# A change to a kernel

A Trainium2 kernel in raw Bass. Each change is traced through the code before it is run; then its result is given, and at the end why.

## The inputs

From the reference program:

~~~python
kernel_name = 'mk_decoder_preln_d1_seqx_r4_1a9427'
~~~

The reference program's inputs, by name, type and shape:

~~~text
x: float32 [8, 112, 256]
ctx_1024: float32 [8, 375, 256]
mask_Bx1xSxS2_ik1: int32 [8, 1, 112, 375]
L0_attn_Wq: float32 [256, 256]
L0_attn_bq: float32 [256]
L0_attn_Wk: float32 [256, 256]
L0_attn_bk: float32 [256]
L0_attn_Wv: float32 [256, 256]
L0_attn_bv: float32 [256]
L0_attn_Wo: float32 [256, 256]
L0_attn_bo: float32 [256]
L0_xattn_Wq: float32 [16, 16]
L0_xattn_Wk: float32 [16, 16]
L0_xattn_Wv: float32 [16, 16]
L0_xattn_Wo: float32 [256, 256]
L0_xattn_bo: float32 [256]
L0_ffn_norm_w: float32 [256]
L0_ffn_Wg: float32 [8, 256]
L0_ffn_Wq: float32 [256, 256]
L0_ffn_Wk: float32 [8, 256, 256]
L0_ffn_Wv: float32 [8, 256, 256]
L0_ffn_Wf: float32 [8, 256, 256]
L0_ffn_gnorm_w: float32 [256]
L0_ffn_Wo: float32 [256, 256]
~~~

## The kernel

This version passes the check below. Parts that the changes do not touch are left out, as marked.

~~~python
import concourse.bass as bass
from concourse import mybir
from contextlib import ExitStack
NB, S, D, NK = 8, 112, 256, 375
KC, NC3 = 125, 3
NE, NT = 8, 21
NSLOT = NT * 128
WC = 2 * 768
C_ID, C_LE, C_LC, C_GT, C_LT, C_BD, C_BD2, C_HM, C_PR, C_SL, C_TH, C_CB = (
    0, 128, 256, 384, 512, 640, 768, 896, 904, 968, 989, 996)
C_CE = C_CB + 112
C_CL = C_CE + 8
C_SB = C_CL + 1
C_N = C_SB + NT
CAP = NB * S
class Queue:
    def __init__(self, sem):
        self.sem, self.n, self.items = sem, 0, []
    def put(self, fn, *waits, sig=True):
        self.items.append((fn, [w for w in waits if w is not None], sig))
        if sig:
            self.n += 1
            return (self.sem, self.n)
        return None
    def dma(self, fn, sem, *waits):
        sem[1] += 16
        self.items.append((fn, [w for w in waits if w is not None], sem[0]))
        return (sem[0], sem[1])
    def play(self, eng):
        seen = {}
        for fn, waits, sig in self.items:
            for s, v in waits:
                if seen.get(id(s), 0) < v:
                    eng.wait_ge(s, v)
# ... lines 35 to 40 left out
def decoder_kernel(nc, x, ctx, ctxT, mask, wself, wos_d, bself, wxq, wxk, wxv, wxo, rows, wg, wmoe, wq_moe, wo_moe,
                   consts, out):
    f32, bf16, i32 = mybir.dt.float32, mybir.dt.bfloat16, mybir.dt.int32
    ALU, ACT, AX = mybir.AluOpType, mybir.ActivationFunctionType, mybir.AxisListType
    X = AX.X
    root = ExitStack()
    with root:
        def sbuf(stack, name, shape, dt=f32):
            return stack.enter_context(nc.sbuf_tensor(name, shape, dt))
        def semaphore(name):
            return root.enter_context(nc.semaphore(name))
        PE, DVE, ACTE, POOL, SP = (Queue(semaphore(n)) for n in ("q_pe", "q_dve", "q_act", "q_pool", "q_sp"))
        dsem = lambda name: [semaphore(name), 0]
        T = {}
        def W(*key):
            return T.get(key)
        ps = root.enter_context(nc.psum_tensor("ps", [128, 8, 512], f32))
        bank_free = {7: None}
        cst = sbuf(root, "cst", [128, C_N])
        xbo = sbuf(root, "xbo", [S, NB, D])
        y = sbuf(root, "y", [S, NB, D])
        wm = sbuf(root, "wm", [128, NE * WC])
        wqm = sbuf(root, "wqm", [128, 2, 256])
        wom = sbuf(root, "wom", [128, 2, 256])
        rw_sb = sbuf(root, "rw_sb", [S, 5, 256])
        pb = sbuf(root, "pb", [S, NB, NE])
        pc = sbuf(root, "pc", [S, NB, NE])
        mb = sbuf(root, "mb", [S, NB, NE])
        mk = sbuf(root, "mk", [S, 2, NB, NE])
        jk = sbuf(root, "jk", [S, 2, NB, NE])
        rs = sbuf(root, "rs", [S, NB, 4])
        tv = sbuf(root, "tv", [S, 2, NB])
        cum = sbuf(root, "cum", [128, NB + 1, NE])
        idf = sbuf(root, "idf", [S, 2, NB])
        idu = sbuf(root, "idu", [S, 2, NB], i32)
        idg = sbuf(root, "idg", [128, NT], i32)
        e8 = sbuf(root, "e8", [128, 6, NE])
        th = sbuf(root, "th", [128, NE, 7])
        stt = sbuf(root, "stt", [128, NB, NE])
        etf = sbuf(root, "etf", [128, 2, NT, NE])
        etr = sbuf(root, "etr", [128, 2, NT])
        st = sbuf(root, "st", [S, NB, 3, 12])
        epow = sbuf(root, "epow", [S, 1])
        zer = sbuf(root, "zer", [128, 256])
        rwt_ = sbuf(root, "rwt", [S, 2, NB])
        idx_ = sbuf(root, "idx", [S, 2, NB], i32)
        segc_ = sbuf(root, "segc", [128, NT])
        eti_ = sbuf(root, "eti", [1, NT], i32)
        one_ = sbuf(root, "one_", [S, 128])
        one8 = sbuf(root, "one8", [128, NE])
        ident = cst[:, C_ID:C_ID + 128]
        x2 = xbo
        xs_d = nc.dram_tensor("xs_d", [NE * CAP, 256], f32)
        o_d = nc.dram_tensor("o_d", [NSLOT, 256], f32)
        att = ExitStack()
        ws = sbuf(att, "ws", [128, 3, 2, 256])
# ... lines 97 to 119 left out
        PR = 4
# ... lines 121 to 127 left out
        yT = sbuf(att, "yT", [128, 2, 2, S])
        sq = sbuf(att, "sq", [S, D])
        x1 = sbuf(att, "x1", [S, 2, D])
        def load(name, dst, src, q=SP, *waits):
            T[name] = q.dma(lambda e: e.dma_start(dst, src), dsem("l_" + name), *waits)
        xr = x.rearrange("b s d -> s b d")
        load("x0", xbo[:, 0:2, :], xr[:, 0:2, :])
# ... lines 135 to 143 left out
        def load_mask(b):
            T["mki", b] = SP.dma(lambda e: e.dma_start(mki[:, b % 2, :], mask[b, 0, :, :]), d_mk[b % 2], W("mkb", b - 2))
        def load_ctx(b):
            T["cx", b] = SP.dma(lambda e: e.dma_start(cx[:, b % 3, :, 0:D], cxr[b]), d_cx[b % 3], W("pv", "c", b - 3))
            T["cxT", b] = SP.dma(lambda e: e.dma_start(cxT[:, b % 3, :, :], ctxT[b].rearrange("(t p) k -> p t k", p=128)),
                                 d_ct[b % 3], W("st", "c", b - 3))
# ... lines 150 to 153 left out
        load("wxv", bdv[:, :], wxv)
        load("wxo", wxo_s[:, :, :], wxo.rearrange("g p n -> p g n"))
        load("wos", wos[:, :, :], wos_d.rearrange("g p n -> p g n"))
        load("wg", wg_s[:, :, :], wg.rearrange("(t p) n -> p t n", p=128))
        load("x", xbo[:, 2:NB, :], xr[:, 2:NB, :])
        load_mask(1)
        load_ctx(1)
        load_ctx(2)
        T["zer"] = POOL.put(lambda e: e.memset(zer[:, :], 0.0))
        zsem = dsem("zsem")
        def clear(i, *waits):
            T["zero"] = SP.dma(lambda e: e.dma_start(
                xs_d[1024 * i:1024 * i + 1024, :].rearrange("(a p) d -> p a d", p=128),
                zer[:, :].unsqueeze(1).to_broadcast([128, 8, 256])), zsem, T["zer"], *waits)
        later = [lambda *w, i=i: clear(i, *w) for i in range(CAP // 128)]
        later += [lambda *w: load("wqm", wqm[:, :, :], wq_moe.rearrange("(t p) n -> p t n", p=128), SP, *w),
                  lambda *w: load("wom", wom[:, :, :], wo_moe.rearrange("(t p) n -> p t n", p=128), SP, *w)]
        later += [lambda *w, i=i: load(f"wm{i}", wm[:, i * WC:(i + 1) * WC].rearrange("p (t n) -> p t n", t=2),
                                       wmoe[i].rearrange("(t p) n -> p t n", p=128), SP, *w) for i in range(NE)]
        ACTE.put(lambda e: e.preload_act_table_set("natural_log_exp_and_others"), sig=False)
        T["epow"] = POOL.put(lambda e: e.memset(epow[:, :], -0.5))
        T["one8"] = POOL.put(lambda e: e.memset(one8[:, :], 1.0))
        T["e5"] = POOL.put(lambda e: e.memset(e8[:, 5, 0:1], 0.0))
        T["ones"] = POOL.put(lambda e: e.memset(one_[:, :], 1.0))
        T["vpad"] = POOL.put(lambda e: e.memset(va[:, :, D:D + 16], 0.0))
        T["cpad"] = POOL.put(lambda e: e.memset(cx[:, :, :, D:D + 16], 0.0))
        def mm(o, l, r, start, stop, *waits, sig=False):
            return PE.put(lambda e: e.matmul(o, l, r, start=start, stop=stop), *waits, sig=sig)
        def tr(o, i, n, *waits, sig=False):
            return PE.put(lambda e: e.transpose(o, i, ident[0:n, 0:n]), *waits, sig=sig)
        def ln_stats(src, b, j, *waits):
            v = st[:, b, j, :]
            a = DVE.put(lambda e: e.bn_stats(v[:, 0:6], src), *waits)
            a = DVE.put(lambda e: e.bn_aggr(v[:, 6:8], v[:, 0:6]), a)
            a = POOL.put(lambda e: e.tensor_scalar(v[:, 8:9], v[:, 7:8], 1e-5, None, ALU.add), a, T["epow"])
            return POOL.put(lambda e: e.tensor_tensor(v[:, 9:10], v[:, 8:9], epow[:, :], ALU.pow), a)
        def ln_apply(dst, src, b, j, *waits):
            v = st[:, b, j, :]
            return DVE.put(lambda e: e.tensor_scalar(dst, src, v[:, 6:7], v[:, 9:10], ALU.subtract, ALU.mult), *waits)
        def xn_stats(kind, b):
            src = xbo[:, b, :] if kind == "s" else x1[:, b % 2, :]
            T["xn_stats", kind, b] = ln_stats(src, b, 0 if kind == "s" else 1, (T["x0"] if b < 2 else T["x"]) if kind == "s" else T["x1", b])
        def make_xn(kind, b):
# ... lines 197 to 203 left out
            else:
                T["x1b", b] = POOL.put(lambda e: e.tensor_tensor(x2[:, b, :], x1[:, b % 2, :], rw_sb[:, 2, :], ALU.add),
                                       T["x1", b], T["xn", "c", b])
        def transpose2(key, src, dst, b, *waits, free=None):
            for t in range(2):
                a = tr(ps[:, 7, S * t:S * t + S], src[:, 128 * t:128 * t + 128], S, bank_free[7], T["ident"], *waits,
                       sig=t == 1)
            T[key + "_tr", b] = a
            r = ACTE.put(lambda e: e.activation(dst.rearrange("p t n -> p (t n)"), ps[:, 7, 0:2 * S], ACT.Copy), a,
                         free)
            bank_free[7] = r
            return r
        def make_xnT(kind, b):
            j = 0 if kind == "s" else 1
            T["xnT", kind, b] = transpose2("xnT" + kind, xn[:, j, :], xnT[:, j, :, :], b,
                                           T["xn", kind, b], free=W("xnT_used", kind, b - 1))
# ... lines 220 to 239 left out
        def make_qz(kind, b):
            k = (0 if kind == "s" else 2) + b % 2
            hm = hms if kind == "s" else hmq
            for t in range(2):
                src = qk[:, b % 2, t, :] if kind == "s" else qx[:, t, :]
                q = DVE if b < 2 and t == 0 else POOL
                T["qz", kind, b, t] = q.put(lambda e, src=src, t=t: e.tensor_tensor(
                    qz[:, k, t, :, :], src.unsqueeze(1).to_broadcast([128, 8, S]), hm[:, :, :], ALU.mult),
                    T["qk" if kind == "s" else "qx", b], T["hms"], W("st", kind, b - 2))
        def cross_q(b):
            for t in range(2):
                a = mm(ps[:, 7, S * t:S * t + S], bdq[:, :], xnT[:, 1, t, :], True, True, bank_free[7],
                       T["xnT", "c", b], T["bdq"], sig=t == 1)
            T["xnT_used", "c", b] = a
            r = ACTE.put(lambda e: e.activation(qx[:, :, :].rearrange("p t n -> p (t n)"), ps[:, 7, 0:2 * S], ACT.Copy),
                         a, W("qz", "c", b - 1, 0), W("qz", "c", b - 1, 1))
            T["qx", b] = bank_free[7] = r
        def mask_bias(b):
            T["mkb", b] = DVE.put(lambda e: e.tensor_scalar(mkb[:, b, :], mki[:, b % 2, :], 0.0, 1e20,
                                                            ALU.is_equal, ALU.mult), T["mki", b])
            if b + 2 < NB:
                load_mask(b + 2)
        def inverse_sums(kind, b):
            k = 0 if kind == "s" else 1
            a = DVE.put(lambda e: e.reciprocal(sm[:, k, :], mx[:, b, k, 1, :]), T["P", kind, b])
            T["smx", kind, b] = DVE.put(lambda e: e.tensor_copy(
                smx[:, k, :, :], sm[:, k, :].unsqueeze(2).to_broadcast([S, 16, 32])), a, W("rT_p", kind, b - 1))
# ... lines 267 to 274 left out
        def normed(kind, b):
            k = 0 if kind == "s" else 1
            r = DVE.put(lambda e: e.tensor_tensor(
                onT[:, k, :, :].rearrange("p t n -> p (t n)"), ps[:, 5 + k, 0:4 * S],
                rT[:, k, :, :].rearrange("p t n -> p (t n)"), ALU.mult), T["rT", kind, b], T["pv", kind, b],
                W("op", kind, b - 1))
            T["onT", kind, b] = bank_free[5 + k] = r
        def out_proj(kind, b):
            k = 0 if kind == "s" else 1
            for g in range(4):
                w = wos[:, g, :] if kind == "s" else fo[:, g, :]
                a = mm(ps[0:S, 7, 0:256], onT[:, k, g, :], w, g == 0, g == 3, bank_free[7], T["onT", kind, b],
                       T["fo"], T["wos"], sig=g == 3)
            T["op", kind, b] = a
            if kind == "s":
                r = DVE.put(lambda e: e.tensor_tensor(x1[:, b % 2, :], ps[0:S, 7, 0:256], xbo[:, b, :], ALU.add), a,
                            T["xbo", b], W("x1b", b - 2))
                T["x1", b] = bank_free[7] = r
            else:
                T["x2", b] = bank_free[7] = DVE.put(lambda e: e.tensor_tensor(
                    x2[:, b, :], ps[0:S, 7, 0:256], x2[:, b, :], ALU.add), a, T["x1b", b])
        def ffn_stats(b):
            T["ffn_stats", b] = ln_stats(x2[:, b, :], b, 2, T["x2", b])
        def ffn_norm1(b):
            T["xh", b] = ln_apply(y[:, b, :], x2[:, b, :], b, 2, T["ffn_stats", b])
            v = st[:, b, 2, :]
            a = ACTE.put(lambda e: e.activation(sq[:, :], y[:, b, :], ACT.Square, accum_out=v[:, 10:11]), T["xh", b],
                         W("sq", b - 1))
            T["sq", b] = a
            a = POOL.put(lambda e: e.tensor_scalar(v[:, 8:9], v[:, 10:11], 1.0 / D, 1e-5, ALU.mult, ALU.add), a)
            T["rr", b] = POOL.put(lambda e: e.tensor_tensor(v[:, 11:12], v[:, 8:9], epow[:, :], ALU.pow), a)
        def ffn_norm2(b):
            v = st[:, b, 2, :]
            T["y", b] = DVE.put(lambda e: e.scalar_tensor_tensor(y[:, b, :], y[:, b, :], v[:, 11:12], rw_sb[:, 3, :],
                                                                 ALU.mult, ALU.mult), T["rr", b], T["xh", b])
        def ffn_yT(b):
            T["yT", b] = transpose2("yT", y[:, b, :], yT[:, b % 2, :, :], b, T["y", b], free=W("yT_used", b - 2))
        def ffn_logits(b):
            for t in range(2):
                a = mm(ps[0:S, 7, 0:NE], yT[:, b % 2, t, :], wg_s[:, t, :], t == 0, t == 1, bank_free[7], T["yT", b],
                       T["wg"], sig=t == 1)
            T["yT_used", b] = a
            c = DVE.put(lambda e: e.tensor_reduce(rs[:, b, 0:1], ps[0:S, 7, 0:NE], axis=X, op=ALU.max, negate=True), a)
            T["pb", b] = bank_free[7] = ACTE.put(lambda e: e.activation(
                pb[:, b, :], ps[0:S, 7, 0:NE], ACT.Exp, bias=rs[:, b, 0:1], accum_out=rs[:, b, 1:2]), c)
            chains["r"] += route(b)
        def seq(fn, *waits):
            return DVE.put(fn, (DVE.sem, DVE.n), *waits)
        xsem = dsem("xsem")
        prio = cst[0:S, C_PR:C_PR + NE]
        def route(b):
            p, q = pb[:, b, :], pc[:, b, :]
            rv = lambda k: rs[:, b, k:k + 1]
            def step(fn, *waits):
                T["route", b] = DVE.put(fn, W("route", b), *waits)
                return T["route", b]
            def best(k):
                return [lambda: step(lambda e: e.tensor_reduce(tv[:, k, b:b + 1], p, axis=X, op=ALU.max)),
                        lambda: step(lambda e: e.scalar_tensor_tensor(q, p, tv[:, k, b:b + 1], prio, ALU.is_equal,
                                                                     ALU.mult)),
                        lambda: step(lambda e: e.tensor_reduce(rv(3), q, axis=X, op=ALU.max)),
                        lambda: step(lambda e: e.tensor_scalar(mk[:, k, b, :], q, rv(3), None, ALU.is_equal))]
            def both():
                T["mb", b] = step(lambda e: e.tensor_tensor(mb[:, b, :], mk[:, 0, b, :], mk[:, 1, b, :], ALU.add))
            def count():
                mm(ps[0:S, 7, 0:NE], cst[0:S, C_LT:C_LT + S], mb[:, b, :], True, True, T["mb", b], bank_free[7])
                a = mm(ps[:, 7, NE:2 * NE], one_[:, :], mb[:, b, :], True, True, T["ones"], sig=True)
                T["q", b] = step(lambda e: e.tensor_tensor(q, ps[0:S, 7, 0:NE], cum[0:S, b, :], ALU.add), a)
                T["cum", b + 1] = bank_free[7] = DVE.put(lambda e: e.tensor_tensor(
                    cum[:, b + 1, :], cum[:, b, :], ps[:, 7, NE:2 * NE], ALU.add))
            def slot(k):
                T["slot", b] = DVE.put(lambda e: e.tensor_tensor_reduce(
                    jk[:, k, b, :], q, mk[:, k, b, :], 1.0, 0.0, ALU.mult, ALU.add, idf[:, k, b:b + 1]), T["q", b])
            def scatter():
                T["idx", b] = DVE.put(lambda e: e.tensor_copy(idu[:, :, b], idf[:, :, b]), T["slot", b])
                for k in range(2):
                    T["xs_all"] = POOL.dma(lambda e, k=k: e.indirect_dma_start(
                        out=xs_d.ap(), out_offset=bass.IndirectOffsetOnAxis(ap=idu[:, k, b:b + 1], axis=0),
                        in_=y[:, b, :], in_offset=None), xsem, T["idx", b], T["y", b], T["zero"])
            wait = lambda: None
            return [wait, lambda: step(lambda e: e.reciprocal(rv(2), rv(1)), T["pb", b]),
                    lambda: step(lambda e: e.tensor_scalar(p, p, rv(2), None, ALU.mult)), *best(0),
                    lambda: step(lambda e: e.scalar_tensor_tensor(p, mk[:, 0, b, :], -4.0, p, ALU.mult, ALU.add)),
                    *best(1), both, wait, wait, count, wait, lambda: slot(0), lambda: slot(1), scatter]
        units = []
        EB, PB = 3, 2
# ... lines 361 to 425 left out
        def prologue(b):
            return [lambda: xn_stats("s", b), lambda: make_xn("s", b), lambda: make_xnT("s", b), lambda: self_qk(b),
                    lambda: (make_qz("s", b), self_v(b))]
        def middle(b):
            return [lambda: (out_proj("s", b), xn_stats("c", b)), lambda: make_xn("c", b),
                    lambda: make_xnT("c", b), lambda: cross_q(b), lambda: make_qz("c", b)]
        def epilogue(b):
            return [lambda: (out_proj("c", b), ffn_stats(b)), lambda: ffn_norm1(b), lambda: ffn_norm2(b),
                    lambda: ffn_yT(b), lambda: ffn_logits(b)]
        def combine():
            T["bdq_p"] = mm(ps[:, 7, 0:128], wxq_s[:, :], wxk_s[:, :], True, True, T["wxq"], T["wxk"], bank_free[7],
                            sig=True)
            T["bdq"] = DVE.put(lambda e: e.scalar_tensor_tensor(bdq[:, :], ps[:, 7, 0:128], -0.0625, cst[:, C_BD:C_BD + 128],
                                                                ALU.mult, ALU.mult), T["bdq_p"])
            for k in range(2):
                for g in (2 * k, 2 * k + 1):
                    a = mm(ps[:, 6 + k, 256 * (g % 2):256 * (g % 2) + 256], bdv[:, :], wxo_s[:, g, :], True, True,
                           T["wxv"], T["wxo"], T["bdq"], sig=True)
                T["fo"] = bank_free[6 + k] = DVE.put(lambda e, k=k: e.tensor_copy(
                    fo[:, 2 * k:2 * k + 2, :].rearrange("p t n -> p (t n)"), ps[:, 6 + k, :]), a)
# ... lines 446 to 452 left out
            T["cum", 0] = DVE.put(lambda e: e.tensor_copy(cum[:, 0, :], cst[:, C_CE:C_CE + NE]), T["cst"])
# ... lines 454 to 468 left out
        TL, VL, SL, NL = 2, 3, 3, 4
        def side_step(n):
            ready = [k for k in "pme" if chains[k] and n - ran[k] >= (2 if n > 11 else 1)]
            if ready:
                k = min(ready, key=lambda k: ran[k])
                chains[k].pop(0)()
                ran[k] = n
        def route_step():
            if chains["r"]:
                chains["r"].pop(0)()
        def need(k, *key):
            while key not in T:
                chains[k].pop(0)()
        def ended(n, f=None):
            if 0 <= n < len(units):
                kind, b, g = units[n]
                if g == (3 if kind == "s" else 15):
                    if f:
                        f(kind, b)
                    return kind, b
            return None
        for n in range(len(units) + NL + 1):
# ... lines 491 to 513 left out
            ended(n - SL, spread_sums)
            route_step()
            side_step(n)
            if n % 3 == 2 and later:
                later.pop(0)(T["E", n])
        for k in "pme":
            while chains[k]:
                chains[k].pop(0)()
                for i in range(4):
                    route_step()
        done_att = (ACTE.sem, ACTE.n), (PE.sem, PE.n), (POOL.sem, POOL.n), (DVE.sem, DVE.n)
        att.close()
        G = lambda name, shape, dt=f32: sbuf(root, name, shape, dt)
        RX, RV = 3, 4
        xs = G("xs", [128, RX, 256])
        xsT = G("xsT", [128, RX, 256])
        kq = G("kq", [128, 2, 512])
        sg = G("sg", [128, 2, 512])
        vv = G("vv", [128, RV, 256])
        u = G("u", [128, 2, 768])
        fm = G("fm", [128, 2, 256])
        ss = G("ss", [128, 2, 256])
        mc = G("mc", [128, RV, 128])
        tcm = G("tcm", [128, 2, 128])
        trm = G("trm", [128, 2, 128])
        pl = G("pl", [128, NT + 1])
        fl = G("fl", [128, 2, NT + 1])
        dc = G("dc", [128, 2, 512])
        ed = G("ed", [128, 2, 256])
# ... lines 543 to 565 left out
        idx, rwt, segc, eti = idx_, rwt_, segc_, eti_
        seg3 = sbuf(root, "seg3", [128, NT, 64])
        seq(lambda e: e.tensor_tensor(e8[:, 0, :], cum[:, NB, :], cum[:, 0, :], ALU.subtract))
        seq(lambda e: e.tensor_tensor(th[:, :, :], e8[:, 0, :].unsqueeze(2).to_broadcast([128, NE, 7]),
                                      cst[:, C_TH:C_TH + 7].unsqueeze(1).to_broadcast([128, NE, 7]), ALU.is_gt))
        seq(lambda e: e.tensor_reduce(e8[:, 1, :], th[:, :, :], axis=X, op=ALU.add))
        seq(lambda e: e.tensor_tensor_scan(e8[:, 3, :], one8[:, :], e8[:, 1, :], 0.0, ALU.mult, ALU.add), T["one8"])
        seq(lambda e: e.tensor_tensor(e8[:, 3, :], e8[:, 3, :], e8[:, 1, :], ALU.subtract))
        seq(lambda e: e.tensor_scalar(e8[:, 3, :], e8[:, 3, :], 128.0, None, ALU.mult))
        T["dl"] = seq(lambda e: e.tensor_tensor(e8[:, 4, :], e8[:, 3, :], cum[:, 0, :], ALU.subtract))
        seq(lambda e: e.tensor_tensor(e8[:, 5, 1:NE], e8[:, 4, 0:NE - 1], e8[:, 4, 1:NE], ALU.subtract), T["e5"])
        seq(lambda e: e.tensor_tensor(etf[:, 0, :, :], cst[:, C_SB:C_SB + NT].unsqueeze(2).to_broadcast([128, NT, NE]),
                                      e8[:, 3, :].unsqueeze(1).to_broadcast([128, NT, NE]), ALU.is_ge))
        seq(lambda e: e.tensor_tensor(etf[:, 1, :, :], etf[:, 0, :, :],
                                      e8[:, 5, :].unsqueeze(1).to_broadcast([128, NT, NE]), ALU.mult))
        seq(lambda e: e.tensor_reduce(etr[:, :, :], etf[:, :, :, :], axis=X, op=ALU.add))
        seq(lambda e: e.tensor_tensor(etr[:, 1, :], etr[:, 1, :], cst[:, C_SL:C_SL + NT], ALU.add))
        T["idg"] = seq(lambda e: e.tensor_scalar(idg[:, :], etr[:, 1, :], cst[:, C_CL:C_CL + 1], None, ALU.min))
        T["eti"] = DVE.put(lambda e: e.tensor_scalar(eti[:, :], etr[0:1, 0, :], float(WC), -float(WC), ALU.mult, ALU.add))
        seq(lambda e: e.tensor_tensor(stt[:, :, :], cum[:, 0:NB, :], e8[:, 4, :].unsqueeze(1).to_broadcast([128, NB, NE]),
                                      ALU.add))
        seq(lambda e: e.tensor_tensor(
            seg3[:, :, :], cst[:, C_SL:C_SL + NT].unsqueeze(2).to_broadcast([128, NT, 64]),
            stt[:, :, :].rearrange("p b n -> p (b n)").unsqueeze(1).to_broadcast([128, NT, 64]), ALU.is_ge), *done_att)
        T["segc"] = seq(lambda e: e.tensor_reduce(segc[:, :], seg3[:, :, :], axis=X, op=ALU.add))
        def token_slots():
            seq(lambda e: e.tensor_tensor(jk[:, :, :, :].rearrange("p k b n -> p (k b) n"),
# ... lines 593 to 596 left out
            T["idx"] = seq(lambda e: e.tensor_tensor(idx[:, :, :], idf[:, :, :], rwt[:, :, :], ALU.add))
# ... lines 598 to 604 left out
        v2 = lambda a: a.rearrange("p (h n) -> p h n", h=2)
        d_xs = [dsem(f"d_xs{i}") for i in range(RX)]
        def bankw(k):
            return bank_free.get(k)
        def g_load(t):
            T["xs", t] = POOL.dma(lambda e: e.indirect_dma_start(
                out=xs[:, t % RX, :], out_offset=None, in_=xs_d.ap(),
                in_offset=bass.IndirectOffsetOnAxis(ap=idg[:, t:t + 1], axis=0)), d_xs[t % RX],
                T["xs_all"], W("xsT_p", t - RX), T["z1"], T["idg"])
        def g_x(t):
            for i in range(2):
                a = tr(ps[:, 4, 128 * i:128 * i + 128], xs[:, t % RX, 128 * i:128 * i + 128], 128, T["xs", t],
                       bankw(4), sig=i == 1)
            T["xsT_p", t] = a
            T["xsT", t] = bank_free[4] = ACTE.put(lambda e: e.activation(xsT[:, t % 2, :], ps[:, 4, 0:256], ACT.Copy),
                                                  a, W("proj", t - 2), T["z1"])
            if t + RX < NT:
                g_load(t + RX)
        def g_proj(t):
            def dyn(o, i, lo, n, start, stop):
                def f(e):
                    off = e.snap(regs[t], min_val=0, max_val=(NE - 1) * WC)
                    return e.matmul(o, xsT[:, t % 2, 128 * i:128 * i + 128],
                                    wm[:, bass.ds(off + (i * 768 + lo), n)], start=start, stop=stop)
                return f
            for i in range(2):
                PE.put(dyn(ps[:, t % 2, 0:256], i, 0, 256, i == 0, i == 1), bankw(t % 2), T["xsT", t],
                       *(T[f"wm{n}"] for n in range(NE)), sig=False)
            for i in range(2):
                a = mm(ps[:, t % 2, 256:512], xsT[:, t % 2, 128 * i:128 * i + 128], wqm[:, i, :], i == 0, i == 1,
                       T["wqm"], sig=i == 1)
            T["pkq", t] = a
            for i in range(2):
                a = PE.put(dyn(ps[:, 2, 0:512], i, 256, 512, i == 0, i == 1), bankw(2), sig=i == 1)
            T["proj", t] = a
        def g_softplus(t):
            r = t % 2
            ACTE.put(lambda e: e.activation(u[:, r, 0:512], ps[:, r, :], ACT.Abs), T["pkq", t], W("g8", t - 2),
                     T["z1"], T["g_all"])
            a = ACTE.put(lambda e: e.activation(u[:, r, 512:768], ps[:, 2, 256:512], ACT.Abs), T["proj", t])
            T["vv", t] = ACTE.put(lambda e: e.activation(vv[:, t % RV, :], ps[:, 2, 0:256], ACT.Copy),
                                  W("ov", t - RV), W("h_p", t - RV))
            a = ACTE.put(lambda e: e.activation(u[:, r, :], u[:, r, :], ACT.Exp, scale=-1.0), a)
            T["u", t] = ACTE.put(lambda e: e.activation(u[:, r, :], u[:, r, :], ACT.Ln, bias=1.0), a)
        def g_logsig(t):
            r = t % 2
            T["ls", t] = DVE.put(lambda e: e.scalar_tensor_tensor(sg[:, r, :], ps[:, r, :], 0.0, u[:, r, 0:512],
                                                                  ALU.min, ALU.subtract), T["u", t], W("kq", t - 2),
                                 T["z1"])
            T["g8", t] = bank_free[2] = DVE.put(lambda e: e.scalar_tensor_tensor(
                fm[:, r, :], ps[:, 2, 256:512], 0.0, u[:, r, 512:768], ALU.min, ALU.subtract), T["vv", t],
                W("G", t - 2), W("ss0", t - 2))
        def g_sig(t):
            r = t % 2
            T["sg", t] = ACTE.put(lambda e: e.activation(sg[:, r, :], sg[:, r, :], ACT.Exp), T["ls", t])
            c = T["ss0", t] = ACTE.put(lambda e: e.activation(ss[:, r, :], fm[:, r, :], ACT.Exp, scale=0.125),
                                       T["g8", t], W("si", t - 2), W("srem", t - 2))
            T["ss", t] = POOL.put(lambda e: e.tensor_scalar(ss[:, r, :], ss[:, r, :], -1.0, 1.0, ALU.mult, ALU.add), c)
        def g_kq(t):
            r = t % 2
            T["kq", t] = bank_free[r] = DVE.put(lambda e: e.tensor_tensor(kq[:, r, :], ps[:, r, :], sg[:, r, :],
                                                                         ALU.mult), T["sg", t],
                                                W("kqT_p", t - 2), W("h_p", t - 2))
        def g_mask(t):
            r = t % 2
            a = tr(ps[:, 7, 0:128], segc[:, t:t + 1].to_broadcast([128, 128]), 128, T["segc"], bankw(7), sig=True)
            row, col = ps[:, 7, 0:128], segc[:, t:t + 1]
            DVE.put(lambda e: e.scalar_tensor_tensor(mc[:, t % RV, :], row, col, le, ALU.is_equal, ALU.mult), a,
                    W("G", t - RV), W("am", t - RV), W("tm", t - RV), T["z1"])
            DVE.put(lambda e: e.scalar_tensor_tensor(tcm[:, r, :], row, col, lc, ALU.is_equal, ALU.mult), W("G", t - 2))
            T["msk", t] = DVE.put(lambda e: e.scalar_tensor_tensor(trm[:, r, :], row, col, gt, ALU.is_equal, ALU.mult))
            c = T["pl", t] = bank_free[7] = DVE.put(lambda e: e.tensor_copy(pl[:, t + 1:t + 2], ps[:, 7, 127:128]),
                                                    T["z5"])
            DVE.put(lambda e: e.tensor_tensor(fl[:, 0, t:t + 1], col, pl[:, t:t + 1], ALU.is_equal), T["pl", t - 1], c)
            T["fl", t] = DVE.put(lambda e: e.tensor_tensor(fl[:, 1, t:t + 1], col, pl[:, t + 1:t + 2], ALU.is_equal))
        def g_kqT(t):
            r = t % 2
            for i in range(4):
                a = tr(ps[:, 3, 128 * i:128 * i + 128], kq[:, r, 128 * i:128 * i + 128], 128, T["kq", t], bankw(3),
                       sig=i == 3)
            T["kqT_p", t] = a
            c = ACTE.put(lambda e: e.activation(qT[:, r, :, :].rearrange("p a n -> p (a n)"), ps[:, 3, 256:512],
                                                ACT.Copy), a, W("p2", t - 2), W("at", t - 2))
            for hb in range(2):
                c = ACTE.put(lambda e, hb=hb: e.activation(
                    ktz[64 * hb:64 * hb + 64, r, hb:4:2, :], v2(ps[64 * hb:64 * hb + 64, 3, 0:256]), ACT.Copy))
            T["kqT", t] = bank_free[3] = c
        def g_decay(t):
            r = t % 2
            mm(ps[:, 4, 0:256], tcm[:, r, :], fm[:, r, :], True, True, T["msk", t], T["g8", t], bankw(4))
            a = mm(ps[:, 4, 256:512], mc[:, t % RV, :], fm[:, r, :], True, True, sig=True)
            b = mm(ps[:, 5, 0:256], trm[:, r, :], fm[:, r, :], True, True, bankw(5), sig=True)
# ... lines 697 to 809 left out
            T["od", t] = SP.dma(lambda e: e.dma_start(o_d[128 * t:128 * t + 128, :], oo[:, r, :]), osem[r], c)
# ... lines 811 to 830 left out
        def f_gather(b):
            for k in range(2):
                T["ga", b] = POOL.dma(lambda e, k=k: e.indirect_dma_start(
                    out=fin[:, b % 4, k, :], out_offset=None, in_=o_d.ap(),
                    in_offset=bass.IndirectOffsetOnAxis(ap=idx[:, k, b:b + 1], axis=0)), gsem[b % 4],
                    T["od", NT - 1], T["od", NT - 2], T["idx"], W("fs", b - 4))
# ... lines 837 to 854 left out
        def f_out(b):
            k0 = 2 + b % 2
            for i in range(2):
                a = mm(ps[0:S, k0, 0:256], fT[:, b % 2, i, :], wom[:, i, :], i == 0, i == 1, T["fT", b], T["wom"],
                       bankw(k0), sig=i == 1)
            T["fo2", b] = a
            c = bank_free[k0] = DVE.put(lambda e: e.tensor_tensor(x2[:, b, :], x2[:, b, :], ps[0:S, k0, 0:256],
                                                                  ALU.add), a)
            T["done"] = SP.dma(lambda e: e.dma_start(out[b], x2[:, b, :]), d_out, c)
        for n in range(NB + 3):
            for f, b in ((f_gather, n), (f_sum, n - 1), (f_norm, n - 2), (f_out, n - 3)):
                if 0 <= b < NB:
                    f(b)
        SP.put(lambda e: e.nop(), T["done"], T["zero"], T["xs_all"], T["od", NT - 1], T["od", NT - 2], sig=False)
        blk = root.enter_context(nc.Block())
        @blk.sync
        def _(e):
            SP.play(e)
        @blk.tensor
        def _(e):
            regs.extend(e.alloc_register(f"expert{t}") for t in range(NT))
            PE.play(e)
        @blk.vector
        def _(e):
            DVE.play(e)
        @blk.scalar
        def _(e):
            ACTE.play(e)
        @blk.gpsimd
        def _(e):
            POOL.play(e)
def constants():
# ... lines 887 to 895 left out
    c[:, C_BD2:C_BD2 + 128] = j // 64 == i // 64
    c[:, C_HM:C_HM + 8] = j // 16 == np.arange(8)[None, :]
    c[:, C_PR:C_PR + 64] = 8 - np.arange(64)[None, :] % 8
    c[:, C_SL:C_SL + 21] = 128 * np.arange(21)[None, :] + j
    c[:, C_TH:C_TH + 7] = 128 * np.arange(7)[None, :]
    c[:, C_CB:C_CB + 112] = np.where(i[:, 0:112] > j, -1e30, 0.0)
    c[:, C_CE:C_CE + 8] = CAP * np.arange(8)[None, :]
    c[:, C_SB:C_SB + 21] = 128 * np.arange(21)[None, :]
    c[:, C_CL] = NE * CAP - 128 + np.arange(128)
    return c
def kernel(**inputs):
    import numpy as np
    import concourse.bacc as bacc
    from concourse.bass_utils import run_bass_kernel_spmd
    g = {k: np.asarray(v) for k, v in inputs.items()}
    c = np.ascontiguousarray
    ffn = np.concatenate([g["L0_ffn_Wk"].transpose(0, 2, 1), g["L0_ffn_Wv"].transpose(0, 2, 1),
                          g["L0_ffn_Wf"].transpose(0, 2, 1)], axis=2)
    def head_rows(w):
        r = np.zeros((4, 4, 32, 256), w.dtype)
        r[:, :, 0:16, :] = w.reshape(4, 4, 16, 256)
        return r.reshape(4, 128, 256)
    wxv = np.zeros((128, 128), g["L0_xattn_Wv"].dtype)
    for j in range(0, 128, 32):
        wxv[j:j + 16, j:j + 16] = g["L0_xattn_Wv"]
    arrays = {
        "x": g["x"], "ctx": g["ctx_1024"], "ctxT": g["ctx_1024"].transpose(0, 2, 1), "mask": g["mask_Bx1xSxS2_ik1"],
        "wself": np.stack([g["L0_attn_Wq"], g["L0_attn_Wk"], g["L0_attn_Wv"]]),
        "wos": head_rows(g["L0_attn_Wo"]),
        "bself": np.stack([g["L0_attn_bq"][0:128], g["L0_attn_bq"][128:], g["L0_attn_bk"][0:128],
                           g["L0_attn_bk"][128:]], axis=1),
        "wxq": np.tile(g["L0_xattn_Wq"], (1, 8)), "wxk": np.tile(g["L0_xattn_Wk"], (1, 8)),
        "wxv": wxv, "wxo": head_rows(g["L0_xattn_Wo"].T),
        "rows": np.concatenate([g["L0_attn_bv"], g["L0_attn_bo"], g["L0_xattn_bo"], g["L0_ffn_norm_w"],
                                g["L0_ffn_gnorm_w"]]),
        "wg": g["L0_ffn_Wg"].T, "wmoe": ffn, "wq_moe": g["L0_ffn_Wq"].T, "wo_moe": g["L0_ffn_Wo"].T,
        "consts": constants(),
    }
    arrays = {"in_" + k: c(v) for k, v in arrays.items()}
    nc = bacc.Bacc("TRN2", target_bir_lowering=False, num_devices=1)
    args = [nc.dram_tensor(k, a.shape, mybir.dt.from_np(a.dtype), kind="ExternalInput").ap() for k, a in arrays.items()]
    args.append(nc.dram_tensor("out0", (NB, S, D), mybir.dt.float32, kind="ExternalOutput").ap())
    decoder_kernel(nc, *args)
    r = run_bass_kernel_spmd(nc, [arrays], core_ids=[0])
    return r.results[0]["out0"]
~~~

## The check

Each version is built for the chip and then run in the instruction-level simulator with its race detector on. The run must end, and the outputs must be finite and agree with the reference within bounds. A version can fail by a data race, a semaphore race, a deadlock, NaN or inf, wrong values, a read of memory that it has not written, or a refusal by the build. The simulator fills memory that was never written with NaN and refuses most reads of bytes that still belong to an earlier tile.

## Change 1, to the kernel above

~~~diff
--- before.py
+++ after.py
@@ -9,8 +9,7 @@
 C_ID, C_LE, C_LC, C_GT, C_LT, C_BD, C_BD2, C_HM, C_PR, C_SL, C_TH, C_CB = (
     0, 128, 256, 384, 512, 640, 768, 896, 904, 968, 989, 996)
 C_CE = C_CB + 112
-C_CL = C_CE + 8
-C_SB = C_CL + 1
+C_SB = C_CE + 8
 C_N = C_SB + NT
 CAP = NB * S
 class Queue:
@@ -58,7 +57,7 @@
         bank_free = {7: None}
         cst = sbuf(root, "cst", [128, C_N])
         xbo = sbuf(root, "xbo", [S, NB, D])
-        y = sbuf(root, "y", [S, NB, D])
+        y = sbuf(root, "y", [S, 3, 2 * D])
         wm = sbuf(root, "wm", [128, NE * WC])
         wqm = sbuf(root, "wqm", [128, 2, 256])
         wom = sbuf(root, "wom", [128, 2, 256])
@@ -74,14 +73,14 @@
         idf = sbuf(root, "idf", [S, 2, NB])
         idu = sbuf(root, "idu", [S, 2, NB], i32)
         idg = sbuf(root, "idg", [128, NT], i32)
-        e8 = sbuf(root, "e8", [128, 6, NE])
+        e8 = sbuf(root, "e8", [128, 7, NE])
         th = sbuf(root, "th", [128, NE, 7])
         stt = sbuf(root, "stt", [128, NB, NE])
-        etf = sbuf(root, "etf", [128, 2, NT, NE])
-        etr = sbuf(root, "etr", [128, 2, NT])
+        etf = sbuf(root, "etf", [128, 3, NT, NE])
+        etr = sbuf(root, "etr", [128, 3, NT])
         st = sbuf(root, "st", [S, NB, 3, 12])
         epow = sbuf(root, "epow", [S, 1])
-        zer = sbuf(root, "zer", [128, 256])
+        zer = sbuf(root, "zer", [1, 2 * D])
         rwt_ = sbuf(root, "rwt", [S, 2, NB])
         idx_ = sbuf(root, "idx", [S, 2, NB], i32)
         segc_ = sbuf(root, "segc", [128, NT])
@@ -90,7 +89,7 @@
         one8 = sbuf(root, "one8", [128, NE])
         ident = cst[:, C_ID:C_ID + 128]
         x2 = xbo
-        xs_d = nc.dram_tensor("xs_d", [NE * CAP, 256], f32)
+        xs_d = nc.dram_tensor("xs_d", [NE * CAP + 1, 2 * D], f32)
         o_d = nc.dram_tensor("o_d", [NSLOT, 256], f32)
         att = ExitStack()
         ws = sbuf(att, "ws", [128, 3, 2, 256])
@@ -161,13 +160,9 @@
         load_ctx(2)
         T["zer"] = POOL.put(lambda e: e.memset(zer[:, :], 0.0))
         zsem = dsem("zsem")
-        def clear(i, *waits):
-            T["zero"] = SP.dma(lambda e: e.dma_start(
-                xs_d[1024 * i:1024 * i + 1024, :].rearrange("(a p) d -> p a d", p=128),
-                zer[:, :].unsqueeze(1).to_broadcast([128, 8, 256])), zsem, T["zer"], *waits)
-        later = [lambda *w, i=i: clear(i, *w) for i in range(CAP // 128)]
-        later += [lambda *w: load("wqm", wqm[:, :, :], wq_moe.rearrange("(t p) n -> p t n", p=128), SP, *w),
-                  lambda *w: load("wom", wom[:, :, :], wo_moe.rearrange("(t p) n -> p t n", p=128), SP, *w)]
+        T["zero"] = SP.dma(lambda e: e.dma_start(xs_d[NE * CAP:NE * CAP + 1, :], zer[:, :]), zsem, T["zer"])
+        load("wqm", wqm[:, :, :], wq_moe.rearrange("(t p) n -> p t n", p=128))
+        later = [lambda *w: load("wom", wom[:, :, :], wo_moe.rearrange("(t p) n -> p t n", p=128), SP, *w)]
         later += [lambda *w, i=i: load(f"wm{i}", wm[:, i * WC:(i + 1) * WC].rearrange("p (t n) -> p t n", t=2),
                                        wmoe[i].rearrange("(t p) n -> p t n", p=128), SP, *w) for i in range(NE)]
         ACTE.put(lambda e: e.preload_act_table_set("natural_log_exp_and_others"), sig=False)
@@ -296,31 +291,46 @@
         def ffn_stats(b):
             T["ffn_stats", b] = ln_stats(x2[:, b, :], b, 2, T["x2", b])
         def ffn_norm1(b):
-            T["xh", b] = ln_apply(y[:, b, :], x2[:, b, :], b, 2, T["ffn_stats", b])
+            T["xh", b] = ln_apply(y[:, b % 3, 0:D], x2[:, b, :], b, 2, T["ffn_stats", b], W("sc", b - 3))
             v = st[:, b, 2, :]
-            a = ACTE.put(lambda e: e.activation(sq[:, :], y[:, b, :], ACT.Square, accum_out=v[:, 10:11]), T["xh", b],
-                         W("sq", b - 1))
+            a = ACTE.put(lambda e: e.activation(sq[:, :], y[:, b % 3, 0:D], ACT.Square, accum_out=v[:, 10:11]), T["xh", b],
+                         W("q", b - 1))
             T["sq", b] = a
             a = POOL.put(lambda e: e.tensor_scalar(v[:, 8:9], v[:, 10:11], 1.0 / D, 1e-5, ALU.mult, ALU.add), a)
             T["rr", b] = POOL.put(lambda e: e.tensor_tensor(v[:, 11:12], v[:, 8:9], epow[:, :], ALU.pow), a)
         def ffn_norm2(b):
             v = st[:, b, 2, :]
-            T["y", b] = DVE.put(lambda e: e.scalar_tensor_tensor(y[:, b, :], y[:, b, :], v[:, 11:12], rw_sb[:, 3, :],
+            T["y", b] = DVE.put(lambda e: e.scalar_tensor_tensor(y[:, b % 3, 0:D], y[:, b % 3, 0:D], v[:, 11:12], rw_sb[:, 3, :],
                                                                  ALU.mult, ALU.mult), T["rr", b], T["xh", b])
         def ffn_yT(b):
-            T["yT", b] = transpose2("yT", y[:, b, :], yT[:, b % 2, :, :], b, T["y", b], free=W("yT_used", b - 2))
+            T["yT", b] = transpose2("yT", y[:, b % 3, 0:D], yT[:, b % 2, :, :], b, T["y", b], free=W("yT_used", b - 2))
         def ffn_logits(b):
             for t in range(2):
                 a = mm(ps[0:S, 7, 0:NE], yT[:, b % 2, t, :], wg_s[:, t, :], t == 0, t == 1, bank_free[7], T["yT", b],
                        T["wg"], sig=t == 1)
-            T["yT_used", b] = a
+            for t in range(2):
+                T["yT_used", b] = mm(ps[0:S, 7, 256:512], yT[:, b % 2, t, :], wqm[:, t, :], t == 0, t == 1, T["wqm"],
+                                     sig=t == 1)
             c = DVE.put(lambda e: e.tensor_reduce(rs[:, b, 0:1], ps[0:S, 7, 0:NE], axis=X, op=ALU.max, negate=True), a)
-            T["pb", b] = bank_free[7] = ACTE.put(lambda e: e.activation(
+            T["pb", b] = ACTE.put(lambda e: e.activation(
                 pb[:, b, :], ps[0:S, 7, 0:NE], ACT.Exp, bias=rs[:, b, 0:1], accum_out=rs[:, b, 1:2]), c)
+            bank_free[7] = ACTE.put(lambda e: e.activation(y[:, b % 3, D:2 * D], ps[0:S, 7, 256:512], ACT.Copy),
+                                    T["yT_used", b])
+            a = ACTE.put(lambda e: e.activation(sq[:, :], ps[0:S, 7, 256:512], ACT.Abs), W("sq", b), W("q", b - 1))
+            bank_free[7] = a
+            a = ACTE.put(lambda e: e.activation(sq[:, :], sq[:, :], ACT.Exp, scale=-1.0), a)
+            T["q1", b] = ACTE.put(lambda e: e.activation(sq[:, :], sq[:, :], ACT.Ln, bias=1.0), a)
             chains["r"] += route(b)
+        def ffn_q1(b):
+            a = DVE.put(lambda e: e.scalar_tensor_tensor(sq[:, :], y[:, b % 3, D:2 * D], 0.0, sq[:, :], ALU.min,
+                                                         ALU.subtract), T["q1", b])
+            T["q2", b] = ACTE.put(lambda e: e.activation(sq[:, :], sq[:, :], ACT.Exp), a)
+        def ffn_q2(b):
+            T["q", b] = DVE.put(lambda e: e.tensor_tensor(y[:, b % 3, D:2 * D], y[:, b % 3, D:2 * D], sq[:, :],
+                                                          ALU.mult), T["q2", b])
         def seq(fn, *waits):
             return DVE.put(fn, (DVE.sem, DVE.n), *waits)
-        xsem = dsem("xsem")
+        xsem = [dsem(f"xsem{i}") for i in range(3)]
         prio = cst[0:S, C_PR:C_PR + NE]
         def route(b):
             p, q = pb[:, b, :], pc[:, b, :]
@@ -348,9 +358,9 @@
             def scatter():
                 T["idx", b] = DVE.put(lambda e: e.tensor_copy(idu[:, :, b], idf[:, :, b]), T["slot", b])
                 for k in range(2):
-                    T["xs_all"] = POOL.dma(lambda e, k=k: e.indirect_dma_start(
+                    T["sc", b] = POOL.dma(lambda e, k=k: e.indirect_dma_start(
                         out=xs_d.ap(), out_offset=bass.IndirectOffsetOnAxis(ap=idu[:, k, b:b + 1], axis=0),
-                        in_=y[:, b, :], in_offset=None), xsem, T["idx", b], T["y", b], T["zero"])
+                        in_=y[:, b % 3, :], in_offset=None), xsem[b % 3], T["idx", b], T["y", b], T["q", b])
             wait = lambda: None
             return [wait, lambda: step(lambda e: e.reciprocal(rv(2), rv(1)), T["pb", b]),
                     lambda: step(lambda e: e.tensor_scalar(p, p, rv(2), None, ALU.mult)), *best(0),
@@ -431,7 +441,7 @@
                     lambda: make_xnT("c", b), lambda: cross_q(b), lambda: make_qz("c", b)]
         def epilogue(b):
             return [lambda: (out_proj("c", b), ffn_stats(b)), lambda: ffn_norm1(b), lambda: ffn_norm2(b),
-                    lambda: ffn_yT(b), lambda: ffn_logits(b)]
+                    lambda: ffn_yT(b), lambda: ffn_logits(b), lambda: ffn_q1(b), lambda: ffn_q2(b)]
         def combine():
             T["bdq_p"] = mm(ps[:, 7, 0:128], wxq_s[:, :], wxk_s[:, :], True, True, T["wxq"], T["wxk"], bank_free[7],
                             sig=True)
@@ -524,13 +534,13 @@
         done_att = (ACTE.sem, ACTE.n), (PE.sem, PE.n), (POOL.sem, POOL.n), (DVE.sem, DVE.n)
         att.close()
         G = lambda name, shape, dt=f32: sbuf(root, name, shape, dt)
-        RX, RV = 3, 4
-        xs = G("xs", [128, RX, 256])
+        RX, RV = 4, 4
+        xs = G("xs", [128, RX, 512])
         xsT = G("xsT", [128, RX, 256])
-        kq = G("kq", [128, 2, 512])
-        sg = G("sg", [128, 2, 512])
+        kq = G("kq", [128, 2, 256])
+        sg = G("sg", [128, 2, 256])
         vv = G("vv", [128, RV, 256])
-        u = G("u", [128, 2, 768])
+        u = G("u", [128, 2, 512])
         fm = G("fm", [128, 2, 256])
         ss = G("ss", [128, 2, 256])
         mc = G("mc", [128, RV, 128])
@@ -574,13 +584,17 @@
         seq(lambda e: e.tensor_scalar(e8[:, 3, :], e8[:, 3, :], 128.0, None, ALU.mult))
         T["dl"] = seq(lambda e: e.tensor_tensor(e8[:, 4, :], e8[:, 3, :], cum[:, 0, :], ALU.subtract))
         seq(lambda e: e.tensor_tensor(e8[:, 5, 1:NE], e8[:, 4, 0:NE - 1], e8[:, 4, 1:NE], ALU.subtract), T["e5"])
+        DVE.put(lambda e: e.tensor_copy(e8[:, 6, 0:1], cum[:, NB, 0:1]))
+        DVE.put(lambda e: e.tensor_tensor(e8[:, 6, 1:NE], cum[:, NB, 1:NE], cum[:, NB, 0:NE - 1], ALU.subtract))
         seq(lambda e: e.tensor_tensor(etf[:, 0, :, :], cst[:, C_SB:C_SB + NT].unsqueeze(2).to_broadcast([128, NT, NE]),
                                       e8[:, 3, :].unsqueeze(1).to_broadcast([128, NT, NE]), ALU.is_ge))
-        seq(lambda e: e.tensor_tensor(etf[:, 1, :, :], etf[:, 0, :, :],
-                                      e8[:, 5, :].unsqueeze(1).to_broadcast([128, NT, NE]), ALU.mult))
+        seq(lambda e: e.tensor_tensor(etf[:, 1:3, :, :], etf[:, 0, :, :].unsqueeze(1).to_broadcast([128, 2, NT, NE]),
+                                      e8[:, 5:7, :].unsqueeze(2).to_broadcast([128, 2, NT, NE]), ALU.mult))
         seq(lambda e: e.tensor_reduce(etr[:, :, :], etf[:, :, :, :], axis=X, op=ALU.add))
         seq(lambda e: e.tensor_tensor(etr[:, 1, :], etr[:, 1, :], cst[:, C_SL:C_SL + NT], ALU.add))
-        T["idg"] = seq(lambda e: e.tensor_scalar(idg[:, :], etr[:, 1, :], cst[:, C_CL:C_CL + 1], None, ALU.min))
+        seq(lambda e: e.tensor_tensor(etr[:, 2, :], etr[:, 1, :], etr[:, 2, :], ALU.is_ge))
+        seq(lambda e: e.scalar_tensor_tensor(etr[:, 1, :], etr[:, 2, :], 2.0 * NE * CAP, etr[:, 1, :], ALU.mult, ALU.add))
+        T["idg"] = seq(lambda e: e.tensor_scalar(idg[:, :], etr[:, 1, :], float(NE * CAP), None, ALU.min))
         T["eti"] = DVE.put(lambda e: e.tensor_scalar(eti[:, :], etr[0:1, 0, :], float(WC), -float(WC), ALU.mult, ALU.add))
         seq(lambda e: e.tensor_tensor(stt[:, :, :], cum[:, 0:NB, :], e8[:, 4, :].unsqueeze(1).to_broadcast([128, NB, NE]),
                                       ALU.add))
@@ -610,7 +624,7 @@
             T["xs", t] = POOL.dma(lambda e: e.indirect_dma_start(
                 out=xs[:, t % RX, :], out_offset=None, in_=xs_d.ap(),
                 in_offset=bass.IndirectOffsetOnAxis(ap=idg[:, t:t + 1], axis=0)), d_xs[t % RX],
-                T["xs_all"], W("xsT_p", t - RX), T["z1"], T["idg"])
+                *(T["sc", b] for b in range(NB - 3, NB)), W("kqT_p", t - RX), T["z1"], T["idg"], T["zero"])
         def g_x(t):
             for i in range(2):
                 a = tr(ps[:, 4, 128 * i:128 * i + 128], xs[:, t % RX, 128 * i:128 * i + 128], 128, T["xs", t],
@@ -618,8 +632,6 @@
             T["xsT_p", t] = a
             T["xsT", t] = bank_free[4] = ACTE.put(lambda e: e.activation(xsT[:, t % 2, :], ps[:, 4, 0:256], ACT.Copy),
                                                   a, W("proj", t - 2), T["z1"])
-            if t + RX < NT:
-                g_load(t + RX)
         def g_proj(t):
             def dyn(o, i, lo, n, start, stop):
                 def f(e):
@@ -628,31 +640,28 @@
                                     wm[:, bass.ds(off + (i * 768 + lo), n)], start=start, stop=stop)
                 return f
             for i in range(2):
-                PE.put(dyn(ps[:, t % 2, 0:256], i, 0, 256, i == 0, i == 1), bankw(t % 2), T["xsT", t],
-                       *(T[f"wm{n}"] for n in range(NE)), sig=False)
-            for i in range(2):
-                a = mm(ps[:, t % 2, 256:512], xsT[:, t % 2, 128 * i:128 * i + 128], wqm[:, i, :], i == 0, i == 1,
-                       T["wqm"], sig=i == 1)
+                a = PE.put(dyn(ps[:, t % 2, 0:256], i, 0, 256, i == 0, i == 1), bankw(t % 2), T["xsT", t],
+                           *(T[f"wm{n}"] for n in range(NE)), sig=i == 1)
             T["pkq", t] = a
             for i in range(2):
                 a = PE.put(dyn(ps[:, 2, 0:512], i, 256, 512, i == 0, i == 1), bankw(2), sig=i == 1)
             T["proj", t] = a
         def g_softplus(t):
             r = t % 2
-            ACTE.put(lambda e: e.activation(u[:, r, 0:512], ps[:, r, :], ACT.Abs), T["pkq", t], W("g8", t - 2),
+            ACTE.put(lambda e: e.activation(u[:, r, 0:256], ps[:, r, 0:256], ACT.Abs), T["pkq", t], W("g8", t - 2),
                      T["z1"], T["g_all"])
-            a = ACTE.put(lambda e: e.activation(u[:, r, 512:768], ps[:, 2, 256:512], ACT.Abs), T["proj", t])
+            a = ACTE.put(lambda e: e.activation(u[:, r, 256:512], ps[:, 2, 256:512], ACT.Abs), T["proj", t])
             T["vv", t] = ACTE.put(lambda e: e.activation(vv[:, t % RV, :], ps[:, 2, 0:256], ACT.Copy),
                                   W("ov", t - RV), W("h_p", t - RV))
             a = ACTE.put(lambda e: e.activation(u[:, r, :], u[:, r, :], ACT.Exp, scale=-1.0), a)
             T["u", t] = ACTE.put(lambda e: e.activation(u[:, r, :], u[:, r, :], ACT.Ln, bias=1.0), a)
         def g_logsig(t):
             r = t % 2
-            T["ls", t] = DVE.put(lambda e: e.scalar_tensor_tensor(sg[:, r, :], ps[:, r, :], 0.0, u[:, r, 0:512],
+            T["ls", t] = DVE.put(lambda e: e.scalar_tensor_tensor(sg[:, r, :], ps[:, r, 0:256], 0.0, u[:, r, 0:256],
                                                                   ALU.min, ALU.subtract), T["u", t], W("kq", t - 2),
                                  T["z1"])
             T["g8", t] = bank_free[2] = DVE.put(lambda e: e.scalar_tensor_tensor(
-                fm[:, r, :], ps[:, 2, 256:512], 0.0, u[:, r, 512:768], ALU.min, ALU.subtract), T["vv", t],
+                fm[:, r, :], ps[:, 2, 256:512], 0.0, u[:, r, 256:512], ALU.min, ALU.subtract), T["vv", t],
                 W("G", t - 2), W("ss0", t - 2))
         def g_sig(t):
             r = t % 2
@@ -662,7 +671,7 @@
             T["ss", t] = POOL.put(lambda e: e.tensor_scalar(ss[:, r, :], ss[:, r, :], -1.0, 1.0, ALU.mult, ALU.add), c)
         def g_kq(t):
             r = t % 2
-            T["kq", t] = bank_free[r] = DVE.put(lambda e: e.tensor_tensor(kq[:, r, :], ps[:, r, :], sg[:, r, :],
+            T["kq", t] = bank_free[r] = DVE.put(lambda e: e.tensor_tensor(kq[:, r, :], ps[:, r, 0:256], sg[:, r, :],
                                                                          ALU.mult), T["sg", t],
                                                 W("kqT_p", t - 2), W("h_p", t - 2))
         def g_mask(t):
@@ -680,9 +689,11 @@
         def g_kqT(t):
             r = t % 2
             for i in range(4):
-                a = tr(ps[:, 3, 128 * i:128 * i + 128], kq[:, r, 128 * i:128 * i + 128], 128, T["kq", t], bankw(3),
-                       sig=i == 3)
+                src = kq[:, r, 128 * i:128 * i + 128] if i < 2 else xs[:, t % RX, 128 * i:128 * i + 128]
+                a = tr(ps[:, 3, 128 * i:128 * i + 128], src, 128, T["kq", t], bankw(3), sig=i == 3)
             T["kqT_p", t] = a
+            if t + RX < NT:
+                g_load(t + RX)
             c = ACTE.put(lambda e: e.activation(qT[:, r, :, :].rearrange("p a n -> p (a n)"), ps[:, 3, 256:512],
                                                 ACT.Copy), a, W("p2", t - 2), W("at", t - 2))
             for hb in range(2):
@@ -865,7 +876,7 @@
             for f, b in ((f_gather, n), (f_sum, n - 1), (f_norm, n - 2), (f_out, n - 3)):
                 if 0 <= b < NB:
                     f(b)
-        SP.put(lambda e: e.nop(), T["done"], T["zero"], T["xs_all"], T["od", NT - 1], T["od", NT - 2], sig=False)
+        SP.put(lambda e: e.nop(), T["done"], T["zero"], *(T["sc", b] for b in range(NB - 3, NB)), T["od", NT - 1], T["od", NT - 2], sig=False)
         blk = root.enter_context(nc.Block())
         @blk.sync
         def _(e):
@@ -901,7 +912,6 @@
     c[:, C_CB:C_CB + 112] = np.where(i[:, 0:112] > j, -1e30, 0.0)
     c[:, C_CE:C_CE + 8] = CAP * np.arange(8)[None, :]
     c[:, C_SB:C_SB + 21] = 128 * np.arange(21)[None, :]
-    c[:, C_CL] = NE * CAP - 128 + np.arange(128)
     return c
 def kernel(**inputs):
     import numpy as np
~~~

### Trace

1. The diff, hunk by hunk.
- Constants: `C_CL` goes, `C_SB` moves down one column, and the `c[:, C_CL]` line goes.
- `y` becomes a 3-slot ring `[S, 3, 512]`; `e8`, `etf` and `etr` gain a plane; `zer` becomes `[1, 512]`.
- `xs_d` becomes `[7169, 512]`; only row 7168 is zeroed; `wqm` loads early; `later` shrinks.
- `ffn_norm1/2` and `ffn_yT` use `y[:, b % 3, 0:D]`; new waits `W("sc", b - 3)` and `W("q", b - 1)`.
- `ffn_logits` adds two matmuls into `ps[0:S, 7, 256:512]` and four ACT instructions; new `ffn_q1`, `ffn_q2` use `sq` and the key `T["q", b]`.
- `xsem` becomes three semaphores; `scatter` waits on `T["q", b]` and sets `T["sc", b]`.
- `RX` becomes 4; `xs` widens; `kq`, `sg` and `u` shrink.
- The `idg` chain gains `e8[:, 6]` and `etr[:, 2]`.
- `g_load` waits change and its call moves to `g_kqT`; the Wq matmuls leave `g_proj`; `g_kqT` transposes `xs[..., 256:512]`.
- The final `nop` waits on `T["sc", 5..7]`.

2. Space. Per partition, `y` falls from 8192 to 6144 bytes and `zer` rises from 1024 to 2048. `etf` adds 672, `etr` 84, `e8` 32, so the root total falls slightly. In the second phase `xs` adds 5120 and `xsT` 1024; `kq`, `sg` and `u` give back 2048 each, 6144 in all. Space is no concern.

3. Bank 7 in `ffn_logits`. PE issues, in order:
- logits `t=0`, waiting on `bank_free[7]`, `T["yT", b]`, `T["wg"]`;
- logits `t=1`, signalling `a` (say `q_pe` = n);
- Wq `t=0` into `ps[0:S, 7, 256:512]`, waiting only on `T["wqm"]`;
- Wq `t=1`, signalling `T["yT_used", b]` = n+1.

The next line is `c = DVE.put(lambda e: e.tensor_reduce(rs[:, b, 0:1], ps[0:S, 7, 0:NE], ...), a)`. The second loop assigns to `T["yT_used", b]` and leaves `a` alone, so the reduce waits for `q_pe >= n` only.

4. Is the reduce ordered against the two Wq matmuls? `wqm` is now loaded during set-up, so its wait is met long before `b = 0` reaches this point and, by `seen`, dropped from `b = 1` on. Neither Wq matmul waits on DVE. The reduce waits for neither of them. Both accesses cover partitions 0 to 111 of bank 7, that is all four quadrants; columns 0:8 against 256:512. The Trainium skill, "PSUM — Partial Sum Buffer", states that two engines on one bank and quadrant at once collide even at disjoint columns, and that the guard must be by bank and quadrant, not address. The TensorE write and the VectorE read are unordered for every `b` from 0 to 7.

5. The ACT `Exp` of `ps[0:S, 7, 0:NE]` waits on `c`, which implies only count n. It too is unordered against the Wq writes to bank 7. The following `Copy` waits on `T["yT_used", b]` and sits behind the `Exp`, which waited for `c`, so that read is clear of both PE and DVE. `bank_free[7]` ends as the `Abs` token, the last reader, which guards the next PE user. The `start=True` of the Wq group clears bits of the bank, not data, and the logits group is complete by then, so the logit values survive.

6. The key `("q", b)` now has two writers: `count()` sets `T["q", b] = step(... tensor_tensor(q, ps[0:S, 7, 0:NE], cum...))`, and `ffn_q2` sets it to the SiLU product. Which comes first? The route list has 16 entries before `count` (wait, 2 steps, 4, 1, 4, `both`, 2 waits gives index 15). `route_step` pops at least one per trip; `ffn_q1` and `ffn_q2` are the next two entries of chain "e". Part of the main loop is left out, so the spacing is not fixed by the printed lines. If `ffn_q2(b)` is traced first, `count` overwrites it with a later DVE token. Then `scatter` waits on a later count of `q_dve`, which covers the product, and `slot` gets its proper token. In the drain loop four route steps follow each pop, so `ffn_q2(7)` comes after eight steps, before `count`. No fault follows on that order.

7. `sq` sharing. Chain "e" traces `ffn_q2(b - 1)` before `ffn_norm1(b)` when epilogues are appended in order, so `W("q", b - 1)` is the product token or a later DVE one. The `Square` then follows the last reader of `sq`. The `Abs` waits on `W("sq", b)`; `Exp` and `Ln` are chained by `a`; `ffn_q1` waits on `T["q1", b]`, a later ACT count than the `Copy` into `y[:, b % 3, D:2*D]`. These orders hold.

8. The `y` ring. `b = 3` rewrites slot 0 under `W("sc", 0)`, the token `(xsem0, 32)`; `b = 6` needs `(xsem0, 64)`. `W` returns `None` if `scatter(b - 3)` is not yet traced. Three epilogues of seven steps separate them against 20 route entries, so the token is probably set, except where the route chain lags; the pacing lines are left out. The `Copy` into the upper half follows `ln_apply(b)` through `T["y", b]`, the transposes and `T["yT_used", b]`. Each semaphore has at most one batch in flight when that wait is present. `g_load` waits on `sc` 5, 6, 7: `xsem2` 64, `xsem0` 96, `xsem1` 96, the full counts.

9. The `idg` chain and unwritten DRAM. `e8[:, 6]` holds differences of `cum[:, NB]`, so the masked sum in `etr[:, 2]` is the end row `cum[NB, e]` of the tile's expert. The two new unchained `DVE.put` lines read `cum[:, NB]`, already covered by the first `seq`. The following `seq` waits on the latest DVE count, so plane 6 is written before its read. For `etr[:, 1]`: `e8[5, 0] = 0` and the sum telescopes to `dl[0] - dl[e]`, with `dl[0] = 0`, giving row = slot − start + `CAP·e`. Rows at or past the end get +14336 and clamp to 7168, the zeroed row, ordered by `T["zero"]`. Valid rows are written whole, 512 wide, by the scatter. No gathered row is unwritten.

10. The expert phase. `xs` slot `t % 4` is last read by the `g_kqT` transposes; `g_load(t + 4)` is traced right after `T["kqT_p", t]` is set and waits on it, and the `g_x` transposes come earlier on PE. The `xs` read in `g_kqT` follows `g_x(t)`'s wait on `T["xs", t]` on the same queue. `u`, `sg` and `kq` slices agree in width: 256 each, `u` 512. Functions left out may still index `kq` or the first `g_load` calls; they cannot be checked here.

11. Weighing. Steps 3 to 5 show a VectorE read and a ScalarE read of bank 7 with no semaphore against TensorE writes to the same bank and quadrants, present on the first batch and on every schedule. The possible missing wait in step 8 is also a race and comes later. The forecast is a data race, a PSUM bank conflict at the `tensor_reduce` in `ffn_logits(0)`.

Verdict before the run: it fails with a data race (chance of passing: 17 in 100).

### Result

The version failed with a data race.

~~~text
PsumBankConflict: PSUM bank conflict (core 0): DVE READ(ps) and the earlier PE WRITE(ps) both use PSUM bank 7, partitions 0-31, and nothing orders them: the earlier instruction is PE instruction #512 and engine DVE is only synchronized with PE instructions through #510.
Prior Instruction I-827 :  PE Matmult out=[dt.float32@ps_set+3840:[[4096, 112], [1, 256]]] in=[dt.float32@wqm_set+256:[[512, 128], [1, 256]], dt.float32@yT_set+112:[[448, 128], [1, 112]]] start_tensor_calc=False stop_tensor_calc=True tile_size=(128, 128) tile_position=(0, 0)  update:S[q_pe]++1
Current Instruction I-4521 : DVE TensorReduce wait:S[q_pe]>=169 out=[dt.float32@rs_set:[[32, 112], [1, 1]]] in=[dt.float32@ps_set+3584:[[4096, 112], [1, 8]]] op=AluOpType.max axis=AxisListType.X negate=True  update:S[q_dve]++1
~~~

## Trying a fix

Steps 3 to 5 found this fault. The prior `Matmult` at ps+3840 (3584 + 256) is Wq `t=1`, PE #512; the `TensorReduce` at ps+3584 waits for `q_pe` 169, the logits signal, reaching only #510. It needs `T["yT_used", b]`, after both Wq matmuls; `Exp` then inherits that order through `c`.

~~~diff
--- before.py
+++ after.py
@@ -312,5 +312,6 @@
                 T["yT_used", b] = mm(ps[0:S, 7, 256:512], yT[:, b % 2, t, :], wqm[:, t, :], t == 0, t == 1, T["wqm"],
                                      sig=t == 1)
-            c = DVE.put(lambda e: e.tensor_reduce(rs[:, b, 0:1], ps[0:S, 7, 0:NE], axis=X, op=ALU.max, negate=True), a)
+            c = DVE.put(lambda e: e.tensor_reduce(rs[:, b, 0:1], ps[0:S, 7, 0:NE], axis=X, op=ALU.max, negate=True),
+                        T["yT_used", b])
             T["pb", b] = ACTE.put(lambda e: e.activation(
                 pb[:, b, :], ps[0:S, 7, 0:NE], ACT.Exp, bias=rs[:, b, 0:1], accum_out=rs[:, b, 1:2]), c)
~~~

The reduce now follows all four matmuls on bank 7, and `Exp`, `Copy` and `Abs` follow in turn. The Wq start clears bits, not logits. The later PE token is already issued, so no cycle or extra space arises. Remaining risks were hidden by the first stop: a missing `sc` wait on the `y` ring, the scatters' dropped wait on `T["zero"]`, or a fault in the new expert-phase indexing. A pass is more likely than not. Chance of passing: 77 in 100.

The patched version passed the check.

The run confirms that the reduce now follows both Wq matmuls, and none of the forecast's remaining risks showed in it; the patched version was not run on a chip. The patch cures the fault for the reduce and, through `c`, for `Exp`. It gives up the overlap of the reduce with the Wq matmuls. The Wq group could instead have gone to another bank, if one were free there.

## Why change 1 failed

The rule comes from the Trainium skill, "PSUM — Partial Sum Buffer": two engines must be kept apart per bank and quadrant, even at disjoint columns. Before the change `a` was the last write to bank 7 ahead of the reduce, so waiting on it was enough.

That page also states that matmuls complete in program order, so the token of the last one covers all four writes.

On a chip. A chip would be harmed when the accesses overlap: by that page the run ends with status 1004 and colliding reads mostly return wrong data (not run).

The trace in hindsight. The forecast was right. Steps 3 and 4 decided it. Step 6 miscounts: the route list has 15 entries before `count`, not 16 (`count` is at index 15, as the step's own sum says); the slip does not touch the forecast. Steps 6, 7, 8 and 10 rested in part on left-out lines. The patched version keeps the shared `("q", b)` key, the `W("sc", b - 3)` wait and step 9's single zero row as the change wrote them, and its whole run showed no fault in them. That holds for the order in which the left-out loops trace these steps; it does not show that `W("sc", b - 3)` would be set under another pacing.

To carry over. When matmuls are added into unused columns of a PSUM bank that another engine already reads, check that every access of another engine to that bank in the same quadrants is ordered against the added matmuls: after the last of them or before the first, by its own wait or through another. A wait for the matmul that wrote the reader's own columns is not enough when the added matmuls come after it.
